# A change to a kernel

A Trainium2 kernel in raw Bass. Each change is traced through the code before it is run; then its result is given, and at the end why.

## The inputs

From the reference program:

~~~python
kernel_name = 'mk_sandwich_d1_jaxref_r2_1db5d2'
_drawn_inputs = setup_inputs
def setup_inputs(seed: int=0):
    np.random.seed(seed)
    _w = jnp.asarray
    def _L0_attn_setup():
        import math
        import jax, jax.numpy as jnp
        import numpy as np
        HID = 1024
        H = 16
        HKV = 8
        D = HID // H
        F = D
        SEQ = 1024
        BATCH = 2
        THETA = 10000.0
        def _rotate_half(x):
            x1, x2 = (x[..., :x.shape[-1] // 2], x[..., x.shape[-1] // 2:])
            return jnp.concatenate((-x2, x1), axis=-1)
        def _softmax_kernel(x, R):
            n = jnp.sqrt(jnp.sum(x * x, axis=-1, keepdims=True))
            x = x / jnp.maximum(n, 1e-06)
            p = jnp.einsum('...d,ed->...e', x, R)
            feats = jnp.concatenate([jnp.sin(p), jnp.cos(p)], axis=-1)
            return feats / math.sqrt(F)
        key = jax.random.key(seed)
        ks = jax.random.split(key, 10)
        s = lambda k, shape, scale=0.02: jax.random.normal(k, shape, dtype=jnp.float32) * scale
        return {'hidden_states': jax.random.normal(ks[0], (BATCH, SEQ, HID), dtype=jnp.float32), 'Wq': s(ks[1], (HID, HID)), 'bq': s(ks[2], (HID,)), 'Wk': s(ks[3], (HKV * D, HID)), 'bk': s(ks[4], (HKV * D,)), 'Wv': s(ks[5], (HKV * D, HID)), 'bv': s(ks[6], (HKV * D,)), 'Wo': s(ks[7], (HID, HID)), 'bo': s(ks[8], (HID,)), 'rand_matrix': jax.random.normal(ks[9], (F // 2, D), dtype=jnp.float32)}
    _L0_attn_in = _L0_attn_setup()
    def _L0_ffn_setup():
        import jax, jax.numpy as jnp
        import numpy as np
        B, L, D = (4, 2048, 1024)
        DF = 4 * D
        CAPACITY_RATIO = 0.5
        key = jax.random.key(seed)
        ks = jax.random.split(key, 4)
        s = 0.02
        return {'x': jax.random.normal(ks[0], (B, L, D), dtype=jnp.float32), 'w_r': jax.random.normal(ks[1], (D,), dtype=jnp.float32) * s, 'b_r': jnp.zeros((), dtype=jnp.float32), 'w1': jax.random.normal(ks[2], (D, DF), dtype=jnp.float32) * s, 'b1': jnp.zeros((DF,), dtype=jnp.float32), 'w2': jax.random.normal(ks[3], (DF, D), dtype=jnp.float32) * s, 'b2': jnp.zeros((D,), dtype=jnp.float32)}
    _L0_ffn_in = _L0_ffn_setup()
    _d = {'L0_attn_hidden_states': _L0_attn_in['hidden_states'], 'L0_attn_Wq': _L0_attn_in['Wq'], 'L0_attn_bq': _L0_attn_in['bq'], 'L0_attn_Wk': _L0_attn_in['Wk'], 'L0_attn_bk': _L0_attn_in['bk'], 'L0_attn_Wv': _L0_attn_in['Wv'], 'L0_attn_bv': _L0_attn_in['bv'], 'L0_attn_Wo': _L0_attn_in['Wo'], 'L0_attn_bo': _L0_attn_in['bo'], 'L0_attn_rand_matrix': _L0_attn_in['rand_matrix'], 'L0_ffn_w_r': _L0_ffn_in['w_r'], 'L0_ffn_b_r': _L0_ffn_in['b_r'], 'L0_ffn_w1': _L0_ffn_in['w1'], 'L0_ffn_b1': _L0_ffn_in['b1'], 'L0_ffn_w2': _L0_ffn_in['w2'], 'L0_ffn_b2': _L0_ffn_in['b2']}
    _x0 = _d['L0_attn_hidden_states']
    _d['L0_attn_hidden_states'] = jax.random.normal(jax.random.fold_in(jax.random.key(seed), 1), (1, 4096, 1024), dtype=_x0.dtype)
    del _x0
    return _d
def setup_inputs(seed=0):
    import zlib
    import numpy as np
    out = dict(_drawn_inputs(seed))
    spreads = {'L0_ffn_b1': (0.0, 0.1), 'L0_ffn_b2': (0.0, 0.1)}
    factors = {}
    for name, (base, spread) in spreads.items():
        noise = np.random.default_rng([zlib.crc32(name.encode()), seed]).standard_normal(out[name].shape)
        drawn = base * np.exp(spread * noise) if base else spread * noise
        out[name] = jnp.asarray(drawn.astype(out[name].dtype))
    for name, factor in factors.items():
        out[name] = (out[name] * factor).astype(out[name].dtype)
    return out
~~~

## The kernel

This version passes the check below. Parts that the changes do not touch are left out, as marked.

~~~python
from contextlib import ExitStack
import concourse.bass as bass
from concourse import mybir
P = 128
F32 = mybir.dt.float32
F32R = mybir.dt.float32r
I32 = mybir.dt.int32
U32 = mybir.dt.uint32
ALU = mybir.AluOpType
ACT = mybir.ActivationFunctionType
AX_X = mybir.AxisListType.X
HEADS, KV_HEADS, HEAD = 16, 8, 64
# ... lines 13 to 20 left out
class Router:
    SIGN = -2 ** 31
    DIGIT = 4
    TRIALS = 2 ** DIGIT - 1
    UPPER, LOWER = 24, 8
    ROUNDS = (UPPER + LOWER) // DIGIT
    ABOVE = 2.0 * 2 ** LOWER
    SEMAPHORES = ("loaded", "step", "counted", "totalled", "sums_read", "over_ready", "over_summed", "rank_ready", "ranked",
                  "ranks_read", "hot_ready", "listed", "list_read")
    def __init__(self, nc, sb, sems, cols, keep, listed, hot_parts, hot_b, past, without=None):
# ... lines 31 to 45 left out
        self.over, self.tie, self.incl, self.excl, self.total = (sb(n, [P, cols]) for n in ("over", "tie", "incl", "excl", "total"))
        self.n_over, self.need = sb("n_over", [P, 1]), sb("need", [P, 1])
        self.sel = sb("sel", [P, cols])
# ... lines 49 to 52 left out
        self.in_a = sb("in_a", [P, cols, self.tiles])
        self.hot_a = sb("hot_a", [P, cols, self.tiles], F32R)
        self.hot_b = hot_b
        self.past = past
        (self.loaded, self.step, self.counted, self.totalled, self.sums_read, self.over_ready, self.over_summed, self.rank_ready,
         self.ranked, self.ranks_read, self.hot_ready, self.listed, self.list_read) = (sems[n] for n in self.SEMAPHORES)
        self.done = past["step"]
    def counts(self):
        once = {n: self.past[n] + 1 for n in ("over_ready", "over_summed", "ranks_read", "list_read")}
        rounds = {n: self.past[n] + self.ROUNDS for n in ("counted", "totalled", "sums_read")}
        return once | rounds | {"loaded": self.past["loaded"] + 16 * 3, "step": self.done, "rank_ready": self.past["rank_ready"] + 2,
                                "ranked": self.past["ranked"] + 2, "hot_ready": self.past["hot_ready"] + self.hot_parts,
                                "listed": self.past["listed"] + self.hot_parts}
    def link(self, dve, instruction):
        self.done += 1
        instruction.then_inc(self.step, 1)
        dve.wait_ge(self.step, self.done)
    def load(self, sp, order_masks, token_ids, count_up, first):
        for dst, src in ((self.masks, order_masks), (self.ids, token_ids[:, first:first + self.cols]), (self.up, count_up)):
            sp.dma_start(dst[:], src).then_inc(self.loaded, 16)
    def keys(self, dve, own):
        v = self.nc.vector
        v.memset(self.ones[:], 1.0)
        v.memset(self.base[:], 0.0)
        self.link(dve, v.tensor_scalar(self.key[:], own.bitcast(I32), 31, self.SIGN, ALU.arith_shift_right, ALU.bitwise_or))
        self.link(dve, v.tensor_tensor(self.key[:], own.bitcast(I32), self.key[:], ALU.bitwise_xor))
        v.tensor_scalar(self.part_key[:, 0, :], self.key[:], self.LOWER, 2 ** self.UPPER - 1, ALU.logical_shift_right, ALU.bitwise_and)
        self.link(dve, v.tensor_scalar(self.part_key[:, 1, :], self.key[:], 2 ** self.LOWER - 1, None, ALU.bitwise_and))
        v.tensor_copy(self.upper[:], self.part_key[:, 0, :])
        self.link(dve, v.tensor_copy(self.lower[:], self.part_key[:, 1, :]))
    def weight(self, r):
        bits = self.UPPER - self.DIGIT * (r + 1)
        return 2.0 ** (bits if bits >= 0 else bits + self.LOWER)
    def candidates(self, dve, r):
        v, cols, trials = self.nc.vector, self.cols, self.TRIALS
        if r == 0:
            dve.wait_ge(self.loaded, self.past["loaded"] + 16 * 3)
        if r == self.UPPER // self.DIGIT:
            v.tensor_scalar(self.above[:], self.upper[:], self.base[:], self.ABOVE, ALU.is_gt, ALU.mult)
            self.link(dve, v.tensor_scalar(self.value[:], self.upper[:], self.base[:], None, ALU.is_equal))
            self.link(dve, v.scalar_tensor_tensor(out=self.value[:], in0=self.lower[:], scalar=1.0, in1=self.value[:],
                                                  op0=ALU.add, op1=ALU.mult))
            v.memset(self.base[:], 1.0)
            self.link(dve, v.tensor_tensor(self.value[:], self.value[:], self.above[:], ALU.add))
        value = self.upper if r < self.UPPER // self.DIGIT else self.value
        self.link(dve, v.tensor_scalar(self.trial[:], self.up[:, 1:1 + trials], self.weight(r), self.base[:], ALU.mult, ALU.add))
        self.link(dve, v.tensor_tensor(self.at_least[:], value[:].unsqueeze(1).to_broadcast([P, trials, cols]),
                                       self.trial[:].unsqueeze(2).to_broadcast([P, trials, cols]), ALU.is_ge))
        v.tensor_reduce(self.lane_count[:], self.at_least[:], AX_X, ALU.add).then_inc(self.counted, 1)
    def settle(self, dve, r, count_ps):
        v = self.nc.vector
        dve.wait_ge(self.totalled, self.past["totalled"] + r + 1)
        v.tensor_scalar(self.enough[:], count_ps, float(self.keep), 0.0, ALU.is_ge, ALU.add,
                        accum_out=self.best[:]).then_inc(self.sums_read, 1)
        dve.wait_ge(self.sums_read, self.past["sums_read"] + r + 1)
        self.link(dve, v.tensor_scalar(self.base[:], self.best[:], self.weight(r), self.base[:], ALU.mult, ALU.add))
    def count(self, pe, r, count_ps):
        pe.wait_ge(self.counted, self.past["counted"] + r + 1)
        if r == 0:
            pe.wait_ge(self.loaded, self.past["loaded"] + 16 * 3)
        self.nc.tensor.matmul(count_ps, self.masks[:, 3, :], self.lane_count[:], start=True, stop=True).then_inc(self.totalled, 1)
    def rank_operands(self, dve, flags):
        v = self.nc.vector
        self.link(dve, v.tensor_tensor_scan(self.incl[:], self.ones[:], flags[:], 0.0, ALU.mult, ALU.add))
        self.link(dve, v.tensor_tensor(self.excl[:], self.incl[:], flags[:], ALU.subtract))
        v.tensor_scalar(self.total[:], flags[:], 0.0, self.incl[:, self.cols - 1:self.cols], ALU.mult, ALU.add).then_inc(self.rank_ready, 1)
    def ties(self, dve):
        v = self.nc.vector
        v.tensor_scalar(self.over[:], self.value[:], self.base[:], 0.0, ALU.is_gt, ALU.add, accum_out=self.n_over[:])
        v.tensor_scalar(self.tie[:], self.value[:], self.base[:], None, ALU.is_equal).then_inc(self.over_ready, 1)
        dve.wait_ge(self.over_ready, self.past["over_ready"] + 1)
        self.rank_operands(dve, self.tie)
    def rank_of(self, pe, n, flags, rank_ps, over_ps):
        if n == 0:
            pe.wait_ge(self.over_ready, self.past["over_ready"] + 1)
            self.nc.tensor.matmul(over_ps, self.masks[:, 3, :], self.n_over[:], start=True, stop=True).then_inc(self.over_summed, 1)
        pe.wait_ge(self.rank_ready, self.past["rank_ready"] + n + 1)
        self.nc.tensor.matmul(rank_ps, self.masks[:, 0, :], self.total[:], start=True, stop=False)
        self.nc.tensor.matmul(rank_ps, self.masks[:, 1, :], self.excl[:], start=False, stop=False)
        self.nc.tensor.matmul(rank_ps, self.masks[:, 2, :], flags[:], start=False, stop=True).then_inc(self.ranked, 1)
# ... lines 133 to 140 stand in the diff
        if self.without is not None:
            self.link(dve, v.tensor_tensor(self.sel[:], self.sel[:], self.without[:], ALU.subtract))
        self.rank_operands(dve, self.sel)
    def places(self, dve, rank_ps):
        v, cols, tiles = self.nc.vector, self.cols, self.tiles
        dve.wait_ge(self.ranked, self.past["ranked"] + 2)
        v.tensor_copy(self.slot_i[:], rank_ps).then_inc(self.ranks_read, 1)
        dve.wait_ge(self.ranks_read, self.past["ranks_read"] + 1)
        self.link(dve, v.tensor_scalar(self.part_i[:, 0, :], self.slot_i[:], P - 1, None, ALU.bitwise_and))
        self.link(dve, v.tensor_scalar(self.part_i[:, 1, :], self.slot_i[:], P.bit_length() - 1, None, ALU.arith_shift_right))
        self.link(dve, v.tensor_copy(self.part[:], self.part_i[:]))
        self.link(dve, v.tensor_tensor(self.total[:], self.sel[:], self.ids[:], ALU.mult))
        self.link(dve, v.tensor_tensor(self.in_a[:], self.up[:, 0:tiles].unsqueeze(1).to_broadcast([P, cols, tiles]),
                                       self.part[:, 1, :].unsqueeze(2).to_broadcast([P, cols, tiles]), ALU.is_equal))
        self.link(dve, v.tensor_tensor(self.hot_a[:], self.in_a[:], self.total[:].unsqueeze(2).to_broadcast([P, cols, tiles]), ALU.mult))
    def hot(self, dve, h):
        at, n = slice(h * self.part_cols, (h + 1) * self.part_cols), self.part_cols
        if h:
            dve.wait_ge(self.listed, self.past["listed"] + h)
        self.nc.vector.tensor_tensor(self.hot_b[:], self.up[:].unsqueeze(1).to_broadcast([P, n, P]),
                                     self.part[:, 0, at].unsqueeze(2).to_broadcast([P, n, P]), ALU.is_equal).then_inc(self.hot_ready, 1)
    def list_part(self, pe, h, chosen_ps):
        pe.wait_ge(self.hot_ready, self.past["hot_ready"] + h + 1)
        for n in range(self.part_cols):
            at = h * self.part_cols + n
            last = self.nc.tensor.matmul(chosen_ps, self.hot_b[:, n, :], self.hot_a[:, at, :], start=(at == 0), stop=(at == self.cols - 1))
        last.then_inc(self.listed, 1)
    def write_list(self, dve, chosen_ps, chosen, chosen_at, ready, rows, per_lane):
        v = self.nc.vector
        dve.wait_ge(self.listed, self.past["listed"] + self.hot_parts)
        v.tensor_copy(chosen, chosen_ps).then_inc(self.list_read, 1)
        dve.wait_ge(self.list_read, self.past["list_read"] + 1)
        row_bits, tile_bits = rows.bit_length() - 1, per_lane.bit_length() - 1
        v.tensor_scalar(self.place[:, 0, :], chosen, 2 ** row_bits - 1, tile_bits, ALU.bitwise_and, ALU.logical_shift_left)
        v.tensor_scalar(self.place[:, 1, :], chosen, row_bits, per_lane - 1, ALU.logical_shift_right, ALU.bitwise_and)
        self.link(dve, v.tensor_scalar(chosen_at, chosen, -2 ** (row_bits + tile_bits), None, ALU.bitwise_and))
        self.link(dve, v.tensor_tensor(chosen_at, chosen_at, self.place[:, 0, :], ALU.bitwise_or))
        v.tensor_tensor(chosen_at, chosen_at, self.place[:, 1, :], ALU.bitwise_or).then_inc(ready, 1)
ROUND = 1.5 * 2.0 ** 23
TURN = 6.283184
GROUP = P // KV_HEADS
def attention_phase(nc, x, w_qkv_t, b_qk, identity, head_sums, cos_t, sin_t, features, phase, v_bias, w_o_t, own_token, o_bias,
                    router, router_bias, order_masks, token_ids, count_up, h_scratch, norm_scratch, feat_scratch, v_scratch, out,
                    scale_out, scores, first_kept, chosen, chosen_at, router_sems, keep):
    tokens, width = x.shape
    KT = width // P
    blocks = tokens // TOK_BLOCK
    SLOTS = 2 * TILES
    K_TILES = KV_HEADS // 2
    Q_TILES = HEADS // 2
    SWEEP = blocks * SLOTS
    ALL = 2 * SWEEP
    A_TILES = blocks * K_TILES
    A_UNITS = 2 * A_TILES
    QK = A_TILES + blocks * Q_TILES
    UNITS = A_UNITS + blocks * Q_TILES
    BATCH = 4
    BATCHES = QK // BATCH
    UNIT_LAG, SCALE_LAG = 2, 5
    TAIL = UNIT_LAG + SCALE_LAG + 2
    MM_BANKS, STAGES, STACKS, SPREADS, RAWS = 3, 10, 3, 4, 4
    PIECES = 6 * KT
    STRIP = P // BATCH
    assert K_TILES == TILES == BATCH and Q_TILES == SLOTS and UNITS == 2 * A_UNITS and ALL % MM_BANKS == 2
    tiles = tokens // P
    SUB = GROUP // 2
    SUBS = GROUP // SUB
    PER_TILE = P // GROUP
    GROUPS = TOK_BLOCK // GROUP
    HALVES = width // 512
    PAIRS = SUB // 2
    feature_scale = 2.0 / HEAD
    XR = 4
    sure = keep // 2
    SURE_TILES = tiles - (keep - sure) // P
# ... lines 216 to 221 stand in the diff
        sem = lambda n: ctx.enter_context(nc.semaphore(n))
        kept = lambda n, s, d=F32: ctx.enter_context(nc.sbuf_tensor(n, s, d))
        region_a = [kept(f"region_a_{e}", [P, KT, TOK_BLOCK], F32R) for e in ("hi", "lo")]
        region_b = [kept(f"region_b_{e}", [P, KT, TOK_BLOCK], F32R) for e in ("hi", "lo")]
        ident = kept("p_ident", [P, P])
        sums = kept("p_sums", [P, STRIP])
        feat_w = kept("p_feat_w", [P, P])
        phases = kept("p_phases", [P, 2])
        bias = kept("p_bias", [P, Q_TILES + K_TILES])
        stats = kept("p_stats", [P, 2, 6])
        moments = [kept(f"p_moments{b}", [P, 2]) for b in range(2)]
        small = kept("p_small", [P, 4])
        var_eps, neg_half, rstd = small[:, 0:1], small[:, 1:2], [small[:, 2 + b:3 + b] for b in range(2)]
        own = kept("m_own", [P, SUB])
        br = kept("m_br", [P, 1])
        with ExitStack() as over:
            sb = lambda n, s, d=F32: over.enter_context(nc.sbuf_tensor("p_" + n, s, d))
            ps = lambda n, s: over.enter_context(nc.psum_tensor("p_" + n, s, F32))
            h_hi, h_lo = [None] * 2, [None] * 2
            for b in (1, 0):
                h_hi[b] = sb(f"h_hi{b}", [P, KT, TOK_BLOCK], F32R)
                h_lo[b] = sb(f"h_lo{b}", [P, KT, TOK_BLOCK], F32R)
            xt = [sb(f"xt{b}", [P, width]) for b in range(2)]
            vout = [sb(f"vout{b}", [P, TOK_BLOCK]) for b in range(2)]
            stacked = [[sb(f"stacked{b}{j}", [P, TOK_BLOCK]) for j in range(2)] for b in range(STACKS)]
            squares = [sb(f"squares{b}", [P, TOK_BLOCK]) for b in range(2)]
            raw = [sb(f"raw{b}", [P, TOK_BLOCK]) for b in range(RAWS)]
            stage = [sb(f"stage{b}", [P, TOK_BLOCK]) for b in range(STAGES)]
            inverse = sb("inverse", [P, TOK_BLOCK])
            spread = [sb(f"spread{b}", [P, TOK_BLOCK]) for b in range(SPREADS)]
            cs = [sb(f"cs{b}", [P, 2, TOK_BLOCK]) for b in range(2)]
            vb = sb("vb", [P, TOK_BLOCK])
            squares += [sb("squares2", [P, TOK_BLOCK]), inverse]
            turn = [ps(f"turn{b}", [P, KT // 2, P]) for b in range(2)]
            mm = [None] * MM_BANKS
            for b in (2, 0, 1):
                mm[b] = ps(f"mm{b}", [P, TOK_BLOCK])
            norm_ps = ps("norm_ps", [P, TOK_BLOCK])
            pair_ps = [ps(f"pair_ps{b}", [P, TOK_BLOCK]) for b in range(2)]
        sb = lambda n, s, d=F32: ctx.enter_context(nc.sbuf_tensor("m_" + n, s, d))
        ps = lambda n, s: ctx.enter_context(nc.psum_tensor("m_" + n, s, F32))
        qf, kf, kraw = [None] * 2, [None] * 2, [None] * 2
        qf[0] = sb("qf0", [P, Q_TILES, TOK_BLOCK])
        vg = [sb(f"vg{b}", [P, GROUPS, HEAD]) for b in range(2)]
        qf[1] = sb("qf1", [P, Q_TILES, TOK_BLOCK])
        kf[1] = sb("kf1", [P, P // SUB, KV_HEADS, SUB])
        att = [sb(f"att{b}", [P, 2, PAIRS, PER_TILE, HEADS]) for b in range(2)]
        bo = sb("bo", [P, width])
        kraw = [sb(f"kraw{b}", [P, KV_HEADS, P]) for b in range(2)]
        kf[0] = sb("kf0", [P, P // SUB, KV_HEADS, SUB])
        ctx_hi, ctx_lo = [None] * 2, [None] * 2
        for b in range(2):
            ctx_hi[b] = sb(f"ctx_hi{b}", [P, P, GROUP // 2], F32R)
            ctx_lo[b] = sb(f"ctx_lo{b}", [P, P, GROUP // 2], F32R)
        y = [sb(f"y{b}", [P, width]) for b in range(2)]
        xr = [sb(f"xr{b}", [P, width]) for b in range(XR)]
        wr = sb("wr", [P, width])
        hot_b = sb("hot_b", [P, SURE_TILES, P], F32R)
        raw_scores = sb("raw_scores", [P, tiles])
        scales = sb("scales", [P, tiles, 2])
        moments2 = sb("moments2", [P, tiles, 2])
        variances = sb("variances", [P, tiles])
        stats1 = sb("stats1", [P, HALVES, 6])
        stats2 = sb("stats2", [P, HALVES, 6])
        moments1 = sb("moments1", [P, 2])
        y_small = sb("y_small", [P, 3])
        y_var, y_rstd, y_shift = y_small[:, 0:1], y_small[:, 1:2], y_small[:, 2:3]
        router_sb = lambda n, s, d=F32: sb("r_" + n, s, d)
        sure_route = Router(nc, router_sb, router_sems, SURE_TILES, sure, sure, 1, hot_b, dict.fromkeys(Router.SEMAPHORES, 0))
        att_ps = [ps(f"att_ps{r}", [P, 4 * P]) for r in range(2)]
        route_ps = ps("route_ps", [P, 4 * P])
        ps("past_mm", [P, 4 * P])
        ctx_ps = [ps(f"ctx_ps{b}", [P, 4 * P]) for b in range(2)]
        y_ps = [ps(f"y_ps{h}", [P, 512]) for h in range(HALVES)]
        wo_hi, wo_lo = [region_a[0], region_b[0]], [region_a[1], region_b[1]]
        ident_in = sem("p_ident_in")
        consts_in = sem("p_consts_in")
        x_in = [sem(f"p_x_in{b}") for b in range(2)]
        half_set = sem("p_half_set")
        measured = sem("p_measured")
# ... lines 302 to 355 left out
        route_count, route_over = route_ps[:, 0:Router.TRIALS], route_ps[:, 16:17]
        route_rank, route_list = route_ps[:, 32:32 + SURE_TILES], route_ps[:, 64:64 + sure // P]
# ... lines 358 to 431 left out
        def _(sp):
# ... lines 433 to 565 left out
            for t in range(tiles + 2):
# ... lines 567 to 580 left out
                if t == 2 * TILES:
# ... lines 582 to 584 left out
                    sure_route.load(sp, order_masks, token_ids, count_up, SURE_AT)
# ... lines 586 to 653 left out
        def _(dve):
# ... lines 655 to 791 left out
            for t in range(tiles + 2):
                if t < tiles:
                    mask(t)
                r = 2 * (t - FIRST_ROUND)
                if 0 < r <= Router.ROUNDS:
                    sure_route.settle(dve, r - 1, route_count)
                if 0 <= r < Router.ROUNDS:
                    sure_route.candidates(dve, r)
                if t == TIES:
                    sure_route.ties(dve)
                if t == LISTING:
                    sure_route.places(dve, route_rank)
                    sure_route.hot(dve, 0)
# ... lines 805 to 811 left out
                if 0 <= r < Router.ROUNDS:
                    sure_route.settle(dve, r, route_count)
                    sure_route.candidates(dve, r + 1)
                if t >= 2:
                    route(t - 2)
                if t == TIES:
                    sure_route.choose(dve, route_rank, route_over)
# ... lines 819 to 822 left out
                if t == SURE_TILES + 1:
                    dve.wait_ge(final, SURE_TILES)
                    sure_route.keys(dve, scores[:, SURE_AT:tiles])
                if t == LISTING:
                    sure_route.write_list(dve, route_list, chosen[:, 0:sure // P], chosen_at[:, 0:sure // P], sure_listed,
                                          GROUP // 2, tiles)
                    nc.vector.memset(first_kept[:, 0:SURE_AT], 0.0)
                    nc.vector.tensor_copy(first_kept[:, SURE_AT:tiles], sure_route.sel[:])
# ... lines 831 to 928 left out
        def _(pe):
# ... lines 930 to 948 left out
                    if tile_of(g - MM_BANKS) is not None:
                        pe.wait_ge(roped, tile_of(g - MM_BANKS) + 1)
                    else:
                        pe.wait_ge(v_added, v_of(g - MM_BANKS) + 1)
                needs = {K_TILES: 2 * KT, SWEEP: 3 * KT, SWEEP + TILES: 4 * KT}
                if g in needs:
                    pe.wait_ge(w_lo_done, needs[g])
                for k in range(KT):
                    if g == 0:
                        pe.wait_ge(w_lo_done, k + 1)
                    if k == KT // 2 and g < TILES - 1:
                        transposes(g + 1)
                    if v is None:
                        c = slice(column_of(tile_of(g)) % TILES * P, (column_of(tile_of(g)) % TILES + 1) * P)
                        terms = split_passes(whi[:, k, c], wlo[:, k, c], hh[:, k, :], hl[:, k, :])
                    else:
                        c = slice(v % TILES * P, (v % TILES + 1) * P)
                        terms = split_passes(hh[:, k, c], hl[:, k, c], whi[:, k, :], wlo[:, k, :])
                    for t, (a, b) in enumerate(terms):
                        last = nc.tensor.matmul(bank[:], a, b, start=(k == 0 and t == 0), stop=(k == KT - 1 and t == 2))
                last.then_inc(mm_done, 1)
            def norms(q):
                pe.wait_ge(squared, BATCH * (q + 1))
                if q:
                    pe.wait_ge(rooted, q)
                for j in range(BATCH):
                    strip = norm_ps[j * STRIP:(j + 1) * STRIP, :]
                    last = nc.tensor.matmul(strip, sums[:], squares[j][:], start=True, stop=True)
                last.then_inc(norm_done, 1)
            def unit(e):
                n = tile_of_unit(e)
                pe.wait_ge(roped, n + 1)
                if e >= 2:
                    pe.wait_ge(drained, e - 1)
                if e < A_UNITS:
                    nc.tensor.matmul(pair_ps[e % 2][:], feat_w[:], stacked[n % STACKS][e % 2][:], start=True, stop=True).then_inc(p_done, 1)
                else:
                    for j in range(2):
                        rows = slice(j * HEAD, (j + 1) * HEAD)
                        last = nc.tensor.matmul(pair_ps[e % 2][rows, :], feat_w[:, rows], stacked[n % STACKS][j][:], start=True, stop=True)
                    last.then_inc(p_done, 1)
            def slot(g):
                if g < ALL:
                    product(g)
                if g == TILES - 1:
                    pe.wait_ge(consts_in, 16 * 5)
                if batch_at(g) is not None:
                    norms(batch_at(g))
                if g >= TILES - 1 and front_at(g) is not None:
                    transposes(front_at(g))
                for e in units_at(g):
                    unit(e)
            def scores_of(t):
                bk, first = t // TILES, t % TILES * P
                if t:
                    pe.wait_ge(masked, t)
                if t % TILES == 0:
                    pe.wait_ge(block_in[bk % 2], 16 * BLOCK_DMAS * (bk // 2 + 1))
                pe.wait_ge(k_laid, t + 1)
                for n in range(PER_TILE):
                    for c in range(SUBS):
                        m = SUBS * n + c
                        tok = slice(first + m * SUB, first + (m + 1) * SUB)
                        for r in range(2):
                            half = slice(r * HEAD, (r + 1) * HEAD)
                            last = nc.tensor.matmul(att_ps[r][c * HEAD:(c + 1) * HEAD, n * HEAD:(n + 1) * HEAD],
                                                    kf[t % 2][half, m, :, :], qf[bk % 2][half, :, tok], start=True, stop=True)
                last.then_inc(att_done, 1)
            def context_of(t):
                bk, first = t // TILES, t % TILES * PER_TILE
                pe.wait_ge(masked, t + 1)
                if t == 0:
                    pe.wait_ge(roped, QK)
                    pe.wait_ge(rooted, BATCHES)
                else:
                    pe.wait_ge(ctx_lo_done, SUBS * t)
                for n in range(PER_TILE):
                    for c in range(SUBS):
                        rows = slice(c * HEAD, (c + 1) * HEAD)
                        for a in range(2):
# ... lines 1029 to 1034 stand in the diff
                    pe.wait_ge(w_lo_done, (5 + h) * KT)
                    pe.wait_ge(drained, UNITS - 1 + h)
# ... lines 1037 to 1042 stand in the diff
                    for i, (a, b) in enumerate(split_passes(a_hi, a_lo, wo_hi[h][:, k, :], wo_lo[h][:, k, :])):
                        last = nc.tensor.matmul(y_ps[h][:], a, b, start=(k == 0 and i == 0), stop=(k == KT - 1 and i == 2))
                last.then_inc(y_done, 1)
            pe.wait_ge(ident_in, 16)
            transposes(0)
            for g in range(ALL):
                slot(g)
            for t in range(tiles + 1):
                if t < tiles:
                    scores_of(t)
# ... lines 1053 to 1073 stand in the diff
def ffn_phase(nc, x1, x1_scale, w1, b1, w2, b2_rows, identity, order_masks, token_ids, count_up, scores, first_kept, chosen,
              chosen_at, router_sems, router_past, out, keep):
    width, hidden = w1.shape
    KT = width // P
    PASSES = 2
    TT = keep // PASSES // P
    CHUNK = 2 * P
    FT = CHUNK // P
    chunks = hidden // CHUNK
    TB = TT * P // TOK_BLOCK
    steps = chunks * TB
    HALVES = width // 512
    OPS = TILES * HALVES
    O_BANKS = 4
    RING = 3
    RES_RING = 2
    PIECES = 4
    HALF_K = KT // 2
    LAG = 2
    cols = scores.shape[1]
    LISTED = keep // PASSES
    LIST_PARTS = 4
    TIES, CHOICE, LISTING = 1 + Router.ROUNDS, 2 + Router.ROUNDS, 3 + Router.ROUNDS
    PEELED = LISTING // (2 * TB) + 1
    assert TB == 2 and OPS == 2 * TILES and TT == 2 * TILES
    with ExitStack() as ctx:
        sb = lambda n, s, d=F32: ctx.enter_context(nc.sbuf_tensor("f_" + n, s, d))
        ps = lambda n, s: ctx.enter_context(nc.psum_tensor("f_" + n, s, F32))
        sem = lambda n: ctx.enter_context(nc.semaphore("f_" + n))
        xt_hi = sb("xt_hi", [P, KT, TT * P], F32R)
        xt_lo = sb("xt_lo", [P, KT, TT * P], F32R)
        acc = sb("acc", [P, TT, width])
        w1_hi = [sb(f"w1_hi{b}", [P, KT, CHUNK], F32R) for b in range(2)]
        w1_lo = [sb(f"w1_lo{b}", [P, KT, CHUNK], F32R) for b in range(2)]
        w2_hi = [sb(f"w2_hi{b}", [P, FT, width], F32R) for b in range(2)]
        w2_lo = [sb(f"w2_lo{b}", [P, FT, width], F32R) for b in range(2)]
        h_hi = [sb(f"h_hi{b}", [P, FT, TOK_BLOCK], F32R) for b in range(2)]
        h_lo = [sb(f"h_lo{b}", [P, FT, TOK_BLOCK], F32R) for b in range(2)]
        act_out = [sb(f"act_out{f}", [P, TOK_BLOCK]) for f in range(FT)]
        raw = sb("raw", [P, width])
        with ExitStack() as over:
            over_sb = lambda n, s, d=F32: over.enter_context(nc.sbuf_tensor("r_" + n, s, d))
            hot_b = over_sb("hot_b", [P, cols // LIST_PARTS, P], F32R)
            route = Router(nc, over_sb, router_sems, cols, keep, LISTED, LIST_PARTS, hot_b, router_past, first_kept)
        rows = [sb(f"rows{b}", [P, width]) for b in range(RING)]
        res = [sb(f"res{b}", [P, width]) for b in range(RES_RING)] + rows
        ident = sb("ident", [P, P])
        bias = sb("bias", [P, hidden // P])
        neg_half = sb("neg_half", [P, 1])
        h_ps = [[ps(f"h_ps{b}{f}", [P, TOK_BLOCK]) for f in range(FT)] for b in range(2)]
        o_ps = [ps(f"o_ps{b}", [P, 512]) for b in range(O_BANKS)]
        x_scale = sb("x_scale", [P, PASSES * TT, 2])
        stats = sb("stats", [P, HALVES, 6])
        moments = [sb(f"moments{b}", [P, 2]) for b in range(2)]
        var_eps = sb("var_eps", [P, 1])
        rstd = [sb(f"rstd{b}", [P, 1]) for b in range(2)]
        shift = [sb(f"shift{b}", [P, 1]) for b in range(2)]
        route_bank = o_ps[O_BANKS - 1]
        route_count, route_over = route_bank[:, 0:Router.TRIALS], route_bank[:, 16:17]
        route_rank, route_list = route_bank[:, 32:32 + cols], route_bank[:, 64:64 + LISTED // P]
        rest_listed = sem("rest_listed")
        consts_in = sem("consts_in")
        parted = {e: sem(f"parted_{e}") for e in ("pool", "dve", "act", "sp")}
        half_set = sem("half_set")
        first_gathered = [sem(f"first_gathered{u}") for u in range(TT)]
        scales_in = sem("scales_in")
        x_normed = sem("x_normed")
        measured = sem("measured")
        scaled = sem("scaled")
        y_normed = sem("y_normed")
        gathered = [sem(f"gathered{b}") for b in range(RING)]
        turned = sem("turned")
        x_hi = sem("x_hi")
        x_lo = sem("x_lo")
        acc_set = [sem(f"acc_set{b}") for b in range(TB)]
        piece_in = sem("piece_in")
        piece_h = sem("piece_h")
        piece_l = sem("piece_l")
        h_mm = sem("h_mm")
        gelu_done = sem("gelu_done")
# ... lines 1154 to 1306 left out
        def _(dve):
# ... lines 1308 to 1368 left out
            def step(hf, i, q):
# ... lines 1370 to 1373 left out
                if beside and 1 <= s <= Router.ROUNDS:
                    route.candidates(dve, s - 1)
                if beside and s == TIES:
                    route.ties(dve)
                if beside and s == LISTING:
# ... lines 1379 to 1386 left out
                if beside and 1 <= s <= Router.ROUNDS:
                    route.settle(dve, s - 1, route_count)
                if beside and s == TIES:
                    route.choose(dve, route_rank, route_over)
                if beside and s == CHOICE:
                    route.places(dve, route_rank)
                    route.hot(dve, 0)
                if beside and s == LISTING:
# ... lines 1395 to 1503 left out
        def _(pe):
# ... lines 1505 to 1520 left out
            def route_at(s, place):
                if 1 <= s and place in (1, KT - 1):
                    pe.wait_ge(added, O_BANKS + OPS * s)
                if place == KT - 1 and 1 <= s <= Router.ROUNDS:
                    route.count(pe, s - 1, route_count)
                if place == KT - 1 and s == TIES:
                    route.rank_of(pe, 0, route.tie, route_rank, route_over)
                if place == KT - 1 and s == CHOICE:
                    route.rank_of(pe, 1, route.sel, route_rank, route_over)
                if s == LISTING and place % LIST_PARTS == 1:
                    route.list_part(pe, place // LIST_PARTS, route_list)
            def route_read(s):
                if 1 <= s <= Router.ROUNDS:
                    pe.wait_ge(route.sums_read, route.past["sums_read"] + s)
                if s == TIES:
                    pe.wait_ge(route.rank_ready, route.past["rank_ready"] + 2)
                if s == CHOICE:
                    pe.wait_ge(route.ranks_read, route.past["ranks_read"] + 1)
                if s == LISTING:
                    pe.wait_ge(route.list_read, route.past["list_read"] + 1)
# ... lines 1541 to 1581 left out
            def step(hf, i, q):
                s = step_of(i, q)
                first(hf, chunk_of(i, q + 1), (q + 1) % (2 * TB), s=s if hf == 0 and isinstance(s, int) and s <= LISTING else None)
# ... lines 1585 to 1599 left out
    earlier = head[:, None] < head[None, :]
# ... lines 1601 to 1616 left out
def build(nc, a, out):
# ... lines 1618 to 1626 left out
    with ExitStack() as shared:
# ... lines 1628 to 1630 left out
        router_sems = {n: shared.enter_context(nc.semaphore("r_" + n)) for n in Router.SEMAPHORES}
# ... lines 1632 to 1666 left out
~~~

## The check

Each version is built for the chip and then run in the instruction-level simulator with its race detector on. The run must end, and the outputs must be finite and agree with the reference within bounds. A version can fail by a data race, a semaphore race, a deadlock, NaN or inf, wrong values, a read of memory that it has not written, or a refusal by the build. The simulator fills memory that was never written with NaN and refuses most reads of bytes that still belong to an earlier tile. The race detector takes semaphore waits and drains, with what follows from them, as order. Queue order serves between TensorE's matmuls and transposes, except in the row-tile case below; on another engine it does not order a compute instruction's write after an earlier compute instruction's read, whatever the distance. It also counts as data races, when nothing orders them, two engines on one PSUM bank and 32-partition quadrant, reads included; two matmuls from different row tiles of one tiling mode into one bank and quadrant; and two Pool instructions in which different Q7 cores both read or both write the same 16 partitions, the cores being counted from each operand's start partition. A wait on an engine's compute instruction covers its earlier compute instructions. Most reads of SBUF or PSUM bytes last written under another tensor's name are refused, padding included.

## Change 1, to the kernel above

~~~diff
--- before.py
+++ after.py
@@ -133,8 +133,8 @@
     def choose(self, dve, rank_ps, over_ps):
         v = self.nc.vector
         dve.wait_ge(self.over_summed, self.past["over_summed"] + 1)
+        dve.wait_ge(self.ranked, self.past["ranked"] + 1)
         self.link(dve, v.tensor_scalar(self.need[:], over_ps, -1.0, float(self.keep), ALU.mult, ALU.add))
-        dve.wait_ge(self.ranked, self.past["ranked"] + 1)
         self.link(dve, v.tensor_scalar(self.sel[:], rank_ps, self.need[:], None, ALU.is_lt))
         self.link(dve, v.tensor_tensor(self.sel[:], self.sel[:], self.tie[:], ALU.mult))
         self.link(dve, v.tensor_tensor(self.sel[:], self.sel[:], self.over[:], ALU.add))
@@ -216,6 +216,7 @@
     SURE_AT = (tiles - SURE_TILES)
     FIRST_ROUND = SURE_TILES + 2
     TIES, LISTING = FIRST_ROUND + 4, FIRST_ROUND + 5
+    ROUTE_PLACE = 2
     BLOCK_DMAS = 1 + SUBS * KV_HEADS
     assert SUBS == HALVES == 2 and SUB * KV_HEADS == HEAD
     with ExitStack() as ctx:
@@ -1029,6 +1030,16 @@
                             last = nc.tensor.matmul(ctx_ps[c][a * HEAD:(a + 1) * HEAD, n * HEAD:(n + 1) * HEAD],
                                                     vg[bk % 2][rows, first + n, :], att[t % 2][rows, a, :, n, :], start=True, stop=True)
                 last.then_inc(ctx_done, 1)
+            def route_beside(t, h):
+                r = 2 * (t - FIRST_ROUND)
+                if h == 0 and 0 < r <= Router.ROUNDS:
+                    sure_route.count(pe, r - 1, route_count)
+                if h == 1 and 0 <= r < Router.ROUNDS:
+                    sure_route.count(pe, r, route_count)
+                if h == 1 and t == TIES:
+                    sure_route.rank_of(pe, 0, sure_route.tie, route_rank, route_over)
+                if h == 0 and t == LISTING:
+                    sure_route.rank_of(pe, 1, sure_route.sel, route_rank, route_over)
             def output(t, h):
                 pe.wait_ge(ctx_lo_done, SUBS * (t + 1))
                 if t == 0:
@@ -1037,6 +1048,8 @@
                 if t:
                     pe.wait_ge(y_added, HALVES * (t - 1) + h + 1)
                 for k in range(KT):
+                    if k == ROUTE_PLACE:
+                        route_beside(t + 1, h)
                     rows = slice(k * HEADS, (k + 1) * HEADS)
                     a_hi = ctx_hi[t % 2][:, rows, :].rearrange("p h g -> p (h g)")
                     a_lo = ctx_lo[t % 2][:, rows, :].rearrange("p h g -> p (h g)")
@@ -1053,21 +1066,12 @@
                 if t == 0:
                     for g in tail_at(t):
                         slot(g)
-                r = 2 * (t - FIRST_ROUND)
                 if t:
                     output(t - 1, 0)
-                if 0 <= r < Router.ROUNDS:
-                    sure_route.count(pe, r, route_count)
-                if t == TIES:
-                    sure_route.rank_of(pe, 0, sure_route.tie, route_rank, route_over)
                 if t < tiles:
                     context_of(t)
                 if t:
                     output(t - 1, 1)
-                if 0 <= r < Router.ROUNDS:
-                    sure_route.count(pe, r + 1, route_count)
-                if t == TIES:
-                    sure_route.rank_of(pe, 1, sure_route.sel, route_rank, route_over)
                 if t == LISTING:
                     sure_route.list_part(pe, 0, route_list)
         return sure_route.counts()
~~~

### Trace

1. The hunks in order.
 - `choose`: the wait on `ranked` moves above the read of `over_ps`. The method serves both Router uses.
 - A constant `ROUTE_PLACE = 2` is added; no storage.
 - `route_beside(t, h)` is added in the PE stream. It issues `count` and `rank_of` into `route_ps`.
 - `output` calls `route_beside(t + 1, h)` at k == 2, inside the accumulation group on `y_ps[h]`.
 - The PE tile loop loses its two `count` calls and two `rank_of` calls; `list_part` stays.

2. The numbers. `x` is (1, 4096, 1024), so tiles = 32 and KT = 8. The build line that sets `keep` is left out; the ratio 0.5 suggests keep = 2048. Then sure = 1024, SURE_TILES = 32 - 8 = 24, FIRST_ROUND = 26, TIES = 30, LISTING = 31. ROUNDS = 32 // 4 = 8. With r = 2(t - 26), r is 0, 2, 4, 6, 8, 10 for t = 26 to 31.

3. Is every round counted once, in order? `output(t - 1, h)` calls `route_beside(t, h)`.
 - t = 26: h = 0 gives nothing, since 0 < 0 is false; h = 1 gives count(0).
 - t = 27: count(1), count(2). t = 28: count(3), count(4). t = 29: count(5), count(6).
 - t = 30: h = 0 gives count(7), since 8 <= 8; h = 1 gives rank_of(0).
 - t = 31: h = 0 gives rank_of(1).
 - t = 32 has r = 12 and gives nothing.
 Eight counts and two ranks run, so `totalled` ends at 8 and `ranked` at 2. `counts()` promises past + ROUNDS and past + 2; the FFN phase's bases stay true.

4. Does a foreign matmul inside the y group damage its sum? At k = 2 the group on `y_ps[h]` is open. A `count` has start=True, which clears written-bits over the bank it writes. The Trainium skill's PSUM page gives that region as the whole 2 KiB bank, and only that bank. `route_ps` is `[P, 4 * P]` in float32, 512 × 4 = 2048 bytes: its own bank, allocated beside `y_ps`. The bits of `y_ps[h]` survive. `last` inside `output` is reassigned by every later k and `route_beside` returns nothing, so `y_done` still rides on the k = 7 matmul.

5. Within `route_ps`, does a later group spoil an earlier result? Columns are 0:15 for counts, 16 for over, 32:56 for ranks, and 64:72 for the list. The over matmul closes before the rank group starts, and the rank start clears bits but not the over data. No count stands between the three matmuls of a rank group, as `rank_of` issues them together.

6. Are DVE reads of `route_ps` apart from PE writes to it? `settle(r)` waits `totalled` r + 1, reads, and waits `sums_read`. Only afterwards does `candidates(r + 1)` raise `counted` to r + 2, the value that count(r + 1) needs. After settle(7), `ties` raises `over_ready`, which the over matmul awaits. So these reads are enclosed.

7. The suspicious place is `choose`. On PE, `over_summed` rises before the three rank matmuls, which write the same bank. A DVE read of `over_ps` after `over_summed` alone could overlap them, and rank_of(0) now sits after `context_of(30)`, inside `output(29, 1)`. The moved line `dve.wait_ge(self.ranked, self.past["ranked"] + 1)` stands before that read, and its increment is on the last rank matmul. Both reads in `choose` follow it. The conflict is closed by that line.

8. The next bank user is rank_of(1) at t = 31. It waits `rank_ready` 2, raised by the second `rank_operands`, which follows the linked read of `rank_ps` into `sel`. Its operands `total` and `excl` are rewritten only after `ranked` 1, so rank_of(0) has finished reading. `places` waits `ranked` 2 before reading ranks and before overwriting `total`. `list_part` waits `hot_ready`, raised after `places`. These hold.

9. Is `lane_count` safe? It is rewritten by `candidates(r + 1)` after `settle(r)` waited on count(r). `masks` is covered by the `loaded` wait in count(0), and PE is one queue.

10. Now deadlock. DVE in iteration 26 runs mask(26), candidates(0), unseen lines, settle(0). PE runs scores_of(26), output(25, 0), context_of(26), then count(0) inside output(25, 1). context_of(26) needs `masked` 27, already issued ahead by DVE. count(0) needs `counted` 1, issued before settle(0). It proceeds.
 Iteration 27: DVE settle(1) needs count(1), inside output(26, 0). That needs `counted` 2 from candidates(1), in DVE iteration 26. DVE's mask(27) needs scores_of(27), which PE issues before output(26, 0). Then candidates(2) releases count(2) in output(26, 1), and settle(2) follows. It proceeds.

11. output(26, 0) also needs `ctx_lo_done` >= 54 and `y_added` >= 51 before reaching k = 2. If DVE raised either only after settle(1) in iteration 27, the two would wait for ever. Those lines (805 to 811 and 819 to 822) are left out. The printed frame suggests otherwise. PE puts context_of(t) between the halves of output(t - 1), and output(t, 0) follows scores_of(t + 1), which fits a drain of tile t in iteration t. For y, `route(t - 2)` comes two tiles late in a loop of tiles + 2, which fits an add one tile late: the 51st add belongs to tile 25, half 0, due in iteration 26. Nothing printed shows a cycle; this remains unproved.

12. Iteration 30: settle(7) needs count(7) in output(29, 0), which needs `counted` 8 from candidates(7) in iteration 29. Then `ties` raises `over_ready` and `rank_ready` 1. PE passes context_of(30) on `masked` 31 and runs rank_of(0) in output(29, 1). `choose` gets `ranked` 1.
 Iteration 31: `places` waits `ranked` 2, from output(30, 0), which needs `rank_ready` 2 from iteration 30. `hot` then feeds `list_part` after output(30, 1), before `write_list`. No cycle among printed lines.

13. The FFN phase's `choose` also gains the early wait. There rank_of(0) needs only `over_ready` and `rank_ready` 1, both raised in `ties` before `choose`. The linked `need` write feeds no PE instruction before `ranked` 1, so nothing circular is made.

14. Names and legality: `ROUTE_PLACE`, `FIRST_ROUND`, `TIES` and `LISTING` belong to the enclosing function, `route_count` and its fellows are set before the streams, and `r` is local. The matmul operands are those used before. No tensor is added.

15. Weighing: coverage, order, banks and operand reuse close. The riskiest access is the read of `over_ps` beside the rank matmuls, closed by the earlier `ranked` wait in `choose`. The remaining doubt is a deadlock through the left-out DVE lines of step 11. The forecast is a pass.

Verdict before the run: it passes the check (chance of passing: 83 in 100).

### Result

The version passed the check. It also gave the right result on a Trainium2 chip.

## Why change 1 passed

A near version failed with a data race:

~~~text
PsumBankConflict: PSUM bank conflict (core 0): DVE READ(m_route_ps) and the earlier PE WRITE(m_route_ps) both use PSUM bank 2, partitions 0-31, and nothing orders them: the earlier instruction is PE instruction #7034 and engine DVE is only synchronized with PE instructions through #7031.
Prior Instruction I-15603 :  PE Matmult out=[dt.float32@m_route_ps_set+32:[[512, 128], [1, 24]]] in=[dt.float32@m_r_tie_set:[[24, 128], [1, 24]], dt.float32@m_r_masks_set+256:[[512, 128], [1, 128]]] start_tensor_calc=False stop_tensor_calc=True tile_size=(128, 128) tile_position=(0, 0)  update:S[r_ranked]++1
[cut]
~~~

From that version to this one:

~~~diff
--- before.py
+++ after.py
@@ -134,6 +134,6 @@
         v = self.nc.vector
         dve.wait_ge(self.over_summed, self.past["over_summed"] + 1)
+        dve.wait_ge(self.ranked, self.past["ranked"] + 1)
         self.link(dve, v.tensor_scalar(self.need[:], over_ps, -1.0, float(self.keep), ALU.mult, ALU.add))
-        dve.wait_ge(self.ranked, self.past["ranked"] + 1)
         self.link(dve, v.tensor_scalar(self.sel[:], rank_ps, self.need[:], None, ALU.is_lt))
         self.link(dve, v.tensor_tensor(self.sel[:], self.sel[:], self.tie[:], ALU.mult))
~~~

The weakest place is the read of `over_ps` in `choose`. On PE, `rank_of(0)` raises `over_summed` with the over matmul, then issues three rank matmuls into the same `route_ps` bank. `over_summed` orders DVE only behind the first of these four.

The line `dve.wait_ge(self.ranked, self.past["ranked"] + 1)`, placed before the `need` instruction, waits for the last rank matmul, which carries the `ranked` increment. It covers the earlier ones.

In the near version that wait stood after `need`. Its message fits: the earlier write is PE #7034, into columns 32 onward, with `update:S[r_ranked]++1`. DVE was synchronized only through #7031, three instructions back, which matches the over matmul. The printed part of the message does not show the DVE instruction, but the two versions differ only in whether the wait stands before or after `need`, so the read of `over_ps` by `need` is the one. Different columns do not help: the message and the Trainium skill's PSUM page both judge by bank and partition quadrant.

The kernel before the change had the late wait too, but issued `rank_of(0)` ahead of `context_of(30)`. A DVE wait on that context work before `choose`, in left-out lines, likely covered the rank matmuls. Now they come after it, inside `output(29, 1)`, so `choose` needs its own wait.

The trace in hindsight. The forecast was right. Step 7 decided it: it named the overlap, the later place of `rank_of(0)` and the line that closes it; the near run confirms the pair's bank and the wait that was missing.

Step 13 is false in "needs only `over_ready` and `rank_ready` 1": in the FFN phase PE reaches that call through `route_at`, which first waits `added`. The over matmul lies behind the same wait, so the moved wait adds no new dependence there.

Step 2 inferred `keep` from the ratio; the message's 24 columns agree with SURE_TILES = 24. Step 11 rested on left-out lines; the pass settles that doubt, since no deadlock arose. Step 10 took it from the unseen `mask` that `masked` 27 is raised there.

To carry over. When matmuls into a PSUM bank are moved later on PE, check each other engine's read of that bank, whatever its columns. Ask whether its waits cover the final matmul issued there, or only an earlier one while a wait of its own on other work used to cover the rest.
